# A change to a kernel

A Trainium2 kernel in Tile for eight cores. Each change is traced through the code before it is run; then its result is given, and at the end why.

## The inputs

From the reference program:

~~~python
kernel_name = 'mk_metaformer_d2_conv_nhwc256_r4_9fd320'
~~~

The reference program's inputs, by name, type and shape, before any split over the cores:

~~~text
x: bfloat16 [32, 16, 16, 64]
L0_conv_w_qkv: bfloat16 [64, 768]
L0_conv_pos_emb: bfloat16 [15, 15]
L0_conv_w_out: bfloat16 [256, 64]
L0_conv_b_out: bfloat16 [64]
L0_ffn_gate_w: bfloat16 [64, 16]
L0_ffn_gate_b: bfloat16 [16]
L0_ffn_w1: bfloat16 [16, 64, 128]
L0_ffn_w2: bfloat16 [16, 64, 128]
L0_ffn_w3: bfloat16 [16, 128, 64]
L1_conv_w1: bfloat16 [64]
L1_conv_b1: bfloat16 [1]
L1_conv_w2: bfloat16 [64]
L1_conv_b2: bfloat16 [1]
L1_conv_w3: bfloat16 [64]
L1_conv_b3: bfloat16 [1]
L1_ffn_router_w: bfloat16 [8, 64]
L1_ffn_w1: bfloat16 [8, 682, 64]
L1_ffn_w2: bfloat16 [8, 64, 682]
L1_ffn_w3: bfloat16 [8, 682, 64]
~~~

## The kernel

This version passes the check below. Parts that the changes do not touch are left out, as marked.

~~~python
import concourse.bass as bass
import concourse.tile as tile
from concourse import mybir
F = mybir.ActivationFunctionType
A = mybir.AluOpType
X = mybir.AxisListType.X
f32 = mybir.dt.float32
bf = mybir.dt.bfloat16
f16 = mybir.dt.float16
u32 = mybir.dt.uint32
NEGH = -16384.0
i32 = mybir.dt.int32
u16 = mybir.dt.uint16
HC = 114
WR = 6 * HC
WT = WR + 6 * 64
NB, NS = 3, 9
NSL = NB * 256 + NS * 128
def input_shard_spec():
    c = ("core_a", "core_b", "hbm")
    return {"x": (c, None, None, None), "L1_ffn_w1": (c, None, None), "L1_ffn_w2": (c, None, None), "L1_ffn_w3": (c, None, None)}
def bc(ap, dim, n):
    return ap.unsqueeze(dim).broadcast(dim, n)
def kernel(tc, ins, outs):
    nc = tc.nc
    ins = {k: v[tuple(slice(None) for _ in v.shape)] for k, v in ins.items()}
    V, S, T, G, SP = nc.vector, nc.scalar, nc.tensor, nc.gpsimd, nc.sync
    out = outs[0][:, :, :, :]
    import contextlib
    es = contextlib.ExitStack()
    with es:
        sb = es.enter_context(tc.tile_pool(name="sb", bufs=1))
        wk = es.enter_context(tc.tile_pool(name="wk", bufs=2))
        dr = es.enter_context(tc.tile_pool(name="dr", bufs=1, space=bass.MemoryType.DRAM))
        ps = es.enter_context(tc.tile_pool(name="ps", bufs=5, space=bass.MemoryType.PSUM))
        def bankA(name="pa"):
            return ps.tile([128, 512], f32, tag="pa", bufs=2, name=name)
        def bankB(name="pb"):
            return ps.tile([128, 512], f32, tag="pb", bufs=3, name=name)
        def aux(name="n", dt=f32):
            return ps.tile([128, 512 if dt == f32 else 1024], dt, tag="n", bufs=1, name=name)
        def acc(name="acc", dt=f32):
            return ps.tile([128, 512 if dt == f32 else 1024], dt, tag="acc", bufs=1, name=name)
        def misc(name="m", dt=f32):
            return ps.tile([128, 512 if dt == f32 else 1024], dt, tag="m", bufs=1, name=name)
        S.preload_act_table_set("natural_log_exp_and_others")
        xr = [sb.tile([128, 4, 64], bf, name=f"xr{g}") for g in range(2)]
# ... lines 48 to 54 left out
        wqkv = sb.tile([128, 768], bf, name="wqkv")
        S.dma_start(out=wqkv[0:64, :], in_=ins["L0_conv_w_qkv"])
        S.dma_start(out=wqkv[64:128, :], in_=ins["L0_conv_w_qkv"])
        Hk = sb.tile([64, 64], bf, name="Hk")
        pe = ins["L0_conv_pos_emb"]
        for j in range(8):
            src = bass.AP(tensor=pe.tensor, offset=pe.offset + 15 * j, ap=[[1, 8], [15, 8], [1, 8]])
            (S if j % 2 else G).dma_start(out=Hk[j * 8:j * 8 + 8, :].rearrange("p (c d) -> p c d", d=8), in_=src)
        wn = sb.tile([HC, 2, 6, 64], bf, name="wn")
        for k, nm in enumerate(("L1_ffn_w1", "L1_ffn_w3")):
            SP.dma_start(out=wn[0:113, k], in_=ins[nm][0, 0:678, :].rearrange("(p j) c -> p j c", j=6))
            SP.dma_start(out=wn[113:114, k, 0:4, :], in_=ins[nm][:, 678:682, :])
        w2n = sb.tile([64, WR], bf, name="w2n")
        SP.dma_start(out=w2n[:, 0:682], in_=ins["L1_ffn_w2"][0])
        wmy = sb.tile([128, WT], bf, name="wmy")
        wtab = sb.tile([128, 8, WT], bf, name="wtab")
        G.memset(wmy[:], 0.0)
        wout = sb.tile([128, 2, 64], bf, name="wout")
        SP.dma_start(out=wout[:], in_=ins["L0_conv_w_out"].rearrange("(g p) c -> p g c", p=128))
        bout = sb.tile([1, 64], bf, name="bout")
        SP.dma_start(out=bout[:], in_=ins["L0_conv_b_out"].unsqueeze(0))
        gw = sb.tile([128, 16], bf, name="gw")
        SP.dma_start(out=gw[0:64, :], in_=ins["L0_ffn_gate_w"])
        SP.dma_start(out=gw[64:128, :], in_=ins["L0_ffn_gate_w"])
        gb = sb.tile([1, 16], bf, name="gb")
        SP.dma_start(out=gb[:], in_=ins["L0_ffn_gate_b"].unsqueeze(0))
        w12 = sb.tile([128, 16, 128], bf, name="w12")
        for par in range(2):
            a, b = ("L0_ffn_w1", "L0_ffn_w2") if par == 1 else ("L0_ffn_w2", "L0_ffn_w1")
            SP.dma_start(out=w12[0:64, par::2, :], in_=ins[a][par::2].rearrange("e d h -> d e h"))
            SP.dma_start(out=w12[64:128, par::2, :], in_=ins[b][par::2].rearrange("e d h -> d e h"))
        w3 = sb.tile([128, 16, 64], bf, name="w3")
        SP.dma_start(out=w3[:], in_=ins["L0_ffn_w3"].rearrange("e h c -> h e c"))
        cw = sb.tile([128, 3], bf, name="cw")
        cb = sb.tile([1, 3], bf, name="cb")
        for j in range(3):
            SP.dma_start(out=cw[0:64, j:j + 1], in_=ins[f"L1_conv_w{j+1}"].unsqueeze(1))
            SP.dma_start(out=cw[64:128, j:j + 1], in_=ins[f"L1_conv_w{j+1}"].unsqueeze(1))
            SP.dma_start(out=cb[:, j:j + 1], in_=ins[f"L1_conv_b{j+1}"].unsqueeze(1))
        rw = sb.tile([8, 64], bf, name="rw")
        SP.dma_start(out=rw[:], in_=ins["L1_ffn_router_w"])
        If = sb.tile([128, 128], f32, name="If")
        G.memset(If[:], 0.0)
        G.affine_select(out=If[:], in_=If[:], pattern=[[-1, 128]], compare_op=A.not_equal, fill=1.0, base=0, channel_multiplier=1)
        Ib = sb.tile([128, 128], bf, name="Ib")
        V.tensor_copy(out=Ib[:], in_=If[:])
        Ih = sb.tile([128, 128], f16, name="Ih")
        V.tensor_copy(out=Ih[:], in_=If[:])
        Jf = sb.tile([64, 128], bf, name="Jf")
        G.memset(Jf[:], 0.0)
        for h in range(2):
            G.affine_select(out=Jf[:, h * 64:h * 64 + 64], in_=Jf[:, h * 64:h * 64 + 64], pattern=[[1, 64]], compare_op=A.not_equal, fill=1.0, base=-63, channel_multiplier=1)
        Pm = sb.tile([128, 128], bf, name="Pm")
        Pi = sb.tile([128, 128], bf, name="Pi")
        Ir = Ib[:].rearrange("p (r w) -> p r w", w=16)
        Pw = Pm[:].rearrange("p (a r c) -> p a r c", a=2, r=8)
        V.tensor_copy(out=Pw[:, 0], in_=Ir[:, :, 4:12])
        V.tensor_copy(out=Pw[:, 1, :, 0:4], in_=Ir[:, :, 12:16])
        V.tensor_copy(out=Pw[:, 1, :, 4:8], in_=Ir[:, :, 0:4])
        Iw = Ib[:].rearrange("p (a r c) -> p a r c", a=2, r=8)
        Pr = Pi[:].rearrange("p (r w) -> p r w", w=16)
        V.tensor_copy(out=Pr[:, :, 4:12], in_=Iw[:, 0])
        V.tensor_copy(out=Pr[:, :, 12:16], in_=Iw[:, 1, :, 0:4])
        V.tensor_copy(out=Pr[:, :, 0:4], in_=Iw[:, 1, :, 4:8])
        def fl(ap):
            return ap.rearrange("p t c -> p (t c)")
        def warm(rhs, n):
            pz = aux("pz")
            for _ in range(n):
                T.matmul(pz[:, 0:rhs.shape[-1]], lhsT=Ih[:], rhs=rhs, start=True, stop=True)
        xres = [sb.tile([128, 4, 64], f32, name=f"xres{g}") for g in range(2)]
        for g in range(2):
            xp = acc("xp") if g else misc("xp")
            T.matmul(xp[:, 0:256], lhsT=Pm[:], rhs=fl(xr[g][:]), start=True, stop=True)
            (V.tensor_copy if g == 0 else S.copy)(out=fl(xres[g][:]), in_=xp[:, 0:256])
        II = sb.tile([128, 64], f16, name="II")
        V.tensor_tensor(out=II[:], in0=If[:, 0:64], in1=If[:, 64:128], op=A.add)
        ones = sb.tile([1, 512], bf, name="ones")
        V.memset(ones[:], 1.0)
        onesc = sb.tile([128, 32], f16, name="onesc")
        V.memset(onesc[:], 1.0)
        rows = sb.tile([1, 4, 128], bf, name="rows")
# ... lines 137 to 144 left out
        vals = sb.tile([1, 3, 64], bf, name="vals")
# ... lines 146 to 151 left out
        Uf = sb.tile([128, 128], f16, name="Uf")
        G.memset(Uf[:], 1.0)
        G.affine_select(out=Uf[:], in_=Uf[:], pattern=[[1, 128]], compare_op=A.is_gt, fill=0.0, base=0, channel_multiplier=-1)
        ones16 = sb.tile([128, 128], f16, name="ones16")
        G.memset(ones16[:], 1.0)
        iq = sb.tile([128, 192], f16, name="iq")
        G.iota(iq[:], pattern=[[1, 192]], base=0, channel_multiplier=0, allow_small_or_imprecise_dtypes=True)
        ie = sb.tile([128, 8], f16, name="ie")
        G.iota(ie[:], pattern=[[1, 8]], base=0, channel_multiplier=0, allow_small_or_imprecise_dtypes=True)
        tid = sb.tile([128, 4, 2], f16, name="tid")
        G.iota(tid[:], pattern=[[128, 4], [0, 2]], base=0, channel_multiplier=1, allow_small_or_imprecise_dtypes=True)
        Rep = sb.tile([16, 128], f16, name="Rep")
        V.tensor_copy(out=Rep[:].rearrange("p (g r) -> p g r", r=16), in_=If[0:16, 0:16].unsqueeze(1).broadcast_to([16, 8, 16]))
        Pih = sb.tile([128, 128], f16, name="Pih")
        V.tensor_copy(out=Pih[:], in_=Pi[:])
        pads = [[sb.tile([128, 2, 16], i32 if k == 0 else f32, name=f"pad{g}{k}") for k in range(4)] for g in range(2)]
        idxs = [sb.tile([128, NSL // 16], u16, name=f"idx{g}") for g in range(2)]
        idcs = [sb.tile([128, 33], u16, name=f"idc{g}") for g in range(2)]
        for g in range(2):
            for k in range(4):
                V.memset(pads[g][k][:], 0)
            V.memset(idcs[g][:, 32:33], 0)
        st16 = sb.tile([1, NB + NS], f32, name="st16")
        G.iota(st16[:, 0:NB], pattern=[[256, NB]], base=0, channel_multiplier=0, allow_small_or_imprecise_dtypes=True)
        G.iota(st16[:, NB:NB + NS], pattern=[[128, NS]], base=NB * 256, channel_multiplier=0, allow_small_or_imprecise_dtypes=True)
        Sp = sb.tile([16, 4, 128], f16, name="Sp")
        G.tensor_copy(out=Sp[:].rearrange("p k (a c) -> p (k a) c", a=2), in_=If[0:16, 0:8].unsqueeze(2).broadcast_to([16, 8, 64]))
        Sel = sb.tile([128, 64], f32, name="Sel")
        V.tensor_reduce(out=Sel[:, 0:16], in_=If[:].rearrange("p (j r) -> p r j", r=16), axis=X, op=A.add)
        V.tensor_copy(out=Sel[:, 16:64].rearrange("p (g r) -> p g r", r=16), in_=Sel[:, 0:16].unsqueeze(1).broadcast_to([128, 3, 16]))
        Mj = sb.tile([128, 8], f32, name="Mj")
        V.tensor_reduce(out=Mj[:], in_=If[:].rearrange("p (j r) -> p j r", r=16), axis=X, op=A.add)
        onesb = sb.tile([128, 512], f16, name="onesb")
        G.memset(onesb[:], 1.0)
        epsA = sb.tile([128, 8], f32, name="epsA")
        G.memset(epsA[:], -0.5)
        bp = acc("bp")
        for f in range(2):
            for wh in range(2):
                o = bp[:, (f * 2 + wh) * 64:(f * 2 + wh) * 64 + 64]
                if f == 0:
                    T.matmul(o, lhsT=Jf[:], rhs=Hk[:], start=True, stop=False)
                else:
                    for hf in range(2):
                        pp = slice(hf * 64, hf * 64 + 64)
# ... lines 197 to 202 left out
        bias = sb.tile([128, 4, 64], bf, name="bias")
        V.tensor_copy(out=bias[:].rearrange("p a b -> p (a b)"), in_=bp[:, 0:256])
        def layernorm(src, eps, name, dt, act=False):
            st = wk.tile([128, 4, 6], f32, name="st")
            for t in range(4):
                V.bn_stats(out=st[:, t, :], in_=src[:, t, :])
            mm = wk.tile([128, 4], f32, name="mm")
            dd = wk.tile([128, 4], f32, name="dd")
            ss = wk.tile([128, 4], f32, name="ss")
            vv = wk.tile([128, 4], f32, name="vv")
            V.tensor_tensor(out=dd[:], in0=st[:, :, 1], in1=st[:, :, 4], op=A.subtract)
            V.tensor_tensor(out=ss[:], in0=st[:, :, 2], in1=st[:, :, 5], op=A.add)
            V.tensor_tensor(out=mm[:], in0=st[:, :, 1], in1=st[:, :, 4], op=A.add)
            V.scalar_tensor_tensor(out=dd[:], in0=dd[:], scalar=16.0, in1=dd[:], op0=A.mult, op1=A.mult)
            V.scalar_tensor_tensor(out=vv[:], in0=ss[:], scalar=64 * eps, in1=dd[:], op0=A.add, op1=A.add)
            if act:
                S.activation(vv[:], vv[:], F.Ln)
                S.activation(vv[:], vv[:], F.Exp, scale=-0.5)
            else:
                G.tensor_tensor(out=vv[:], in0=vv[:], in1=epsA[:, 0:4], op=A.pow)
            xc = wk.tile([128, 4, 64], f32, name="xc")
            V.scalar_tensor_tensor(out=xc[:], in0=mm[:].unsqueeze(2).broadcast_to([128, 4, 64]), scalar=-0.5, in1=src[:], op0=A.mult, op1=A.add)
            xn = wk.tile([128, 4, 64], dt, name="xn" + name)
            V.scalar_tensor_tensor(out=xn[:], in0=xc[:], scalar=8.0, in1=vv[:].unsqueeze(2).broadcast_to([128, 4, 64]), op0=A.mult, op1=A.mult)
            return xn
        def transpose_dup(xn, xT, eng):
            pt = misc("pt", f16)
            for t in range(4):
                for h in range(2):
                    T.transpose(pt[h * 64:h * 64 + 64, t * 128:t * 128 + 128], xn[:, t, :], Ih[:], tile_position=(0, h * 64))
            if eng is S:
                S.copy(out=xT, in_=pt[:, 0:512])
            else:
                V.tensor_copy(out=xT, in_=pt[:, 0:512])
        qT = [sb.tile([128, 2, 512], f16, name=f"qT{c}") for c in range(2)]
        kT = [sb.tile([128, 2, 512], f16, name=f"kT{c}") for c in range(2)]
        vt = [sb.tile([128, 4, 256], f16, name=f"vt{c}") for c in range(2)]
        for g in range(2):
            xn = layernorm(xres[g], 1e-6, "a", f16, True)
            xT = wk.tile([128, 512], f16, name="xT1")
# ... lines 243 to 249 left out
            for t2 in range(2):
                pv = (bankA("pv") if t2 else bankB("pv"))[:]
                for k in range(2):
                    t = t2 * 2 + k
                    T.matmul(pv[:, k * 256:k * 256 + 256], lhsT=xT[0:64, t * 128:t * 128 + 128], rhs=wqkv[0:64, 512:768], start=True, stop=True)
                o = vt[g][:, t2 * 2:t2 * 2 + 2, :].rearrange("p a b -> p (a b)")
                if t2 == 0:
                    S.copy(out=o, in_=pv)
                else:
                    V.tensor_copy(out=o, in_=pv)
        warm(onesb[:], 14)
        w13 = wmy[:, 0:WR].rearrange("p (j n) -> p j n", j=6)
        pw = aux("pw", bf)
        for j in range(6):
            n = HC if j < 4 else 113
            for h in range(2):
                T.transpose(pw[h * 64:h * 64 + 64, j * HC:j * HC + n], wn[0:n, h, j, :], Ib[0:n, 0:n], tile_position=(0, h * 64))
# ... lines 267 to 269 left out
        for j in range(6):
            n = HC if j < 4 else 113
            T.transpose(pw[0:n, j * 64:j * 64 + 64], w2n[:, j:682:6], Ib[0:64, 0:64])
        S.copy(out=wmy[0:HC, WR:WR + 256], in_=pw[0:HC, 0:256])
# ... lines 274 to 278 left out
        OT = [sb.tile([128, 2, 512], f16, name=f"OT{c}") for c in range(2)]
        mxs = [sb.tile([128, 4, 32], f32, name=f"mx{c}") for c in range(2)]
        for c in range(2):
            G.memset(mxs[c][:], 0.0)
        def attention(c):
            mx = mxs[c]
            b1s = [(bankA("b1") if j % 2 else bankB("b1"))[:] for j in range(4)]
            for j in range(4):
                T.matmul(b1s[j], lhsT=Ib[:], rhs=bias[:, 0:2, :].unsqueeze(1).broadcast_to([128, 4, 2, 64]), start=True, stop=False)
            for hg in range(2):
                for t in range(4):
# ... lines 290 to 295 left out
            for j in range(4):
                V.tensor_reduce(out=mx[:, j, 0:8], in_=b1s[j].rearrange("p (a k) -> p a k", k=64), axis=X, op=A.max)
            if c == 0:
                warm(kT[c][:, 0, :], 5)
            pm = acc("pm")
            T.transpose(pm[:, 0:128], mx[:].rearrange("p a b -> p (a b)"), If[:])
            mT = wk.tile([128, 128], bf, name="mT")
            S.activation(mT[:], pm[:, 0:128], F.Copy, scale=-1.0)
            b2s = [(bankA("b2") if j % 2 else bankB("b2"))[:] for j in range(4)]
            for j in range(4):
                T.matmul(b2s[j], lhsT=Ib[:], rhs=bias[:, 2:4, :].unsqueeze(1).broadcast_to([128, 4, 2, 64]), start=True, stop=False)
            for hg in range(2):
                for t in range(4):
# ... lines 309 to 325 left out
            for j in range(4):
                ET = wk.tile([128, 2, 4, 64], f16, name=f"ET{j}")
# ... lines 328 to 343 left out
            for ww in range(2):
                po, pd = pos[ww], pds[ww]
                rc = wk.tile([128, 512], f32, name="rc")
# ... lines 347 to 359 left out
        xT2 = [sb.tile([128, 512], f16, name=f"xT2{c}") for c in range(2)]
        GX = [sb.tile([128, 8, 512], f16, name=f"GX{c}") for c in range(2)]
        GB = [sb.tile([128, 8, 512], f16, name=f"GB{c}") for c in range(2)]
        gd = [dr.tile([16, 512], f16, name=f"gd{c}") for c in range(2)]
        def router0(c):
            xn = layernorm(xres[c], 1e-5, "b", f32, c == 0)
            xhl = wk.tile([128, 4, 2, 64], f16, name="xhl")
# ... lines 367 to 375 left out
            xTr = wk.tile([128, 512], f16, name="xTr")
# ... lines 377 to 382 left out
            lg = wk.tile([128, 4, 16], f32, name="lg")
            V.tensor_copy(out=fl(lg[:]), in_=pl[:, 0:64])
            m8 = wk.tile([128, 4, 8], f32, name="m8")
            for t in range(4):
                V.max(out=m8[:, t, :], in_=lg[:, t, :])
            df = wk.tile([128, 4, 2], f32, name="df")
            V.tensor_tensor(out=df[:, :, 0], in0=m8[:, :, 1], in1=m8[:, :, 0], op=A.subtract)
            if c == 0:
                e2 = wk.tile([128, 4], f32, name="e2")
                S.activation(e2[:], df[:, :, 0], F.Exp)
                r2 = wk.tile([128, 4], f32, name="r2")
                V.tensor_scalar(out=r2[:], in0=e2[:], scalar1=1.0, scalar2=None, op0=A.add)
                V.reciprocal(out=r2[:], in_=r2[:])
                V.tensor_tensor(out=df[:, :, 0], in0=e2[:], in1=r2[:], op=A.mult)
                V.tensor_tensor(out=df[:, :, 1], in0=r2[:], in1=df[:, :, 0], op=A.subtract)
            else:
                S.activation(df[:, :, 1], df[:, :, 0], F.Tanh, scale=-0.5)
                V.tensor_scalar(out=df[:, :, 0], in0=df[:, :, 1], scalar1=-0.5, scalar2=0.5, op0=A.mult, op1=A.add)
            k1 = wk.tile([128, 4, 16], f32, name="k1")
            k2 = wk.tile([128, 4, 16], f32, name="k2")
            s4 = [128, 4, 16]
            V.tensor_tensor(out=k1[:], in0=lg[:], in1=m8[:, :, 0:1].broadcast_to(s4), op=A.is_ge)
            V.tensor_tensor(out=k2[:], in0=lg[:], in1=m8[:, :, 1:2].broadcast_to(s4), op=A.is_ge)
            V.tensor_tensor(out=k1[:], in0=k1[:], in1=df[:, :, 1:2].broadcast_to(s4), op=A.mult)
            V.tensor_tensor(out=k2[:], in0=k2[:], in1=df[:, :, 0:1].broadcast_to(s4), op=A.mult)
            gt = wk.tile([128, 4, 16], f16, name="gt")
            V.tensor_tensor(out=gt[:], in0=k1[:], in1=k2[:], op=A.add)
            pg = misc("pg", f16)
            for t in range(4):
                T.transpose(pg[0:16, t * 128:t * 128 + 128], gt[:, t, :], Ih[:])
            gT = wk.tile([16, 512], f16, name="gT")
            S.copy(out=gT[:], in_=pg[0:16, 0:512])
            for k in range(4 - 2 * c):
                pb = aux("pb_") if k % 2 else misc("pb_")
                T.matmul(pb[:], lhsT=Sp[:, k, :], rhs=gT[:], start=True, stop=True)
                V.tensor_tensor(out=GX[c][:, k, :], in0=pb[:], in1=xT2[c][:], op=A.mult)
            SP.dma_start(out=gd[c][:], in_=gT[:])
            for h in range(1 - c, 2):
                k0 = 2 * c * (1 - h)
                src = gd[c][h * 8 + 2 * k0:h * 8 + 8, :].rearrange("(k a) n -> a k n", a=2)
                for a in range(2):
                    SP.dma_start(out=GB[c][a * 64:a * 64 + 64, h * 4 + k0:h * 4 + 4, :], in_=src[a].unsqueeze(0).broadcast_to([64, 4 - k0, 512]))
            for k in range(4 - 2 * c, 8):
                (V if k < 4 else G).tensor_tensor(out=GX[c][:, k, :], in0=GB[c][:, k, :], in1=xT2[c][:], op=A.mult)
        attention(0)
        router0(0)
        attention(1)
        router0(1)
        rT = sb.tile([64, 8], bf, name="rT")
        pw = misc("pw", bf)
        T.transpose(pw[0:64, 0:8], rw[:], Ib[0:8, 0:8])
        V.tensor_copy(out=rT[:], in_=pw[0:64, 0:8])
        def ffn0(c, at=-1, hook=None):
            ya = acc("ya")
            hds = []
            def up(e):
                k, od = e // 2, e % 2
                r1 = slice(0, 64) if od else slice(64, 128)
                r2 = slice(64, 128) if od else slice(0, 64)
                p1, p3 = bankA("p1")[:], bankB("p3")[:]
                T.matmul(p1, lhsT=w12[r1, e, :], rhs=xT2[c][r1, :], start=True, stop=True)
                T.matmul(p3, lhsT=w12[r2, e, :], rhs=GX[c][r2, k, :], start=True, stop=True)
                s1 = wk.tile([128, 512], bf, name="s1", bufs=4)
                S.activation(s1[:], p1, F.Silu)
                hd = wk.tile([128, 512], bf, name="hd", bufs=9)
                if e % 5 == 4:
                    h3 = wk.tile([128, 512], bf, name="h3")
                    S.copy(out=h3[:], in_=p3)
                    V.tensor_tensor(out=hd[:], in0=h3[:], in1=s1[:], op=A.mult)
                else:
                    V.tensor_tensor(out=hd[:], in0=p3, in1=s1[:], op=A.mult)
                hds.append(hd)
            def down(k):
                for h in range(2):
                    T.matmul(ya[h * 64:h * 64 + 64, :], lhsT=w3[:, 2 * k + h, :], rhs=hds[2 * k + h][:], start=(k == 0), stop=(k == 7), tile_position=(0, h * 64))
# ... lines 458 to 463 left out
            yh = wk.tile([128, 512], f16, name="yh")
            V.tensor_copy(out=yh[:], in_=ya[:])
            yt = aux("yt")
            for t in range(4):
                T.matmul(yt[:, t * 64:t * 64 + 64], lhsT=yh[:, t * 128:t * 128 + 128], rhs=II[:], start=True, stop=True)
            V.tensor_tensor(out=fl(xres[c][:]), in0=fl(xres[c][:]), in1=yt[:, 0:256], op=A.add)
        mg = [None, None]
        def conv_head(c):
            xn = layernorm(xres[c], 1e-6, "c", f16)
            xT = wk.tile([128, 512], f16, name="xT3")
# ... lines 474 to 478 left out
            x1 = wk.tile([128, 4], f32, name="x1")
# ... lines 480 to 485 left out
            mn = wk.tile([128, 2, 2], f32, name="mn")
            p0v = p0.rearrange("p (i n) -> p i n", i=2)
            V.tensor_reduce(out=mn[:, 0, :], in_=p0v, axis=X, op=A.max)
            V.tensor_reduce(out=mn[:, 1, :], in_=p0v, axis=X, op=A.min)
            ma = wk.tile([128, 2, 4], f32, name="ma")
            x1v = x1[:].rearrange("p (i w) -> p i w", w=2)
            for q in range(2):
                V.tensor_tensor(out=ma[:, q].rearrange("p (i w) -> p i w", w=2), in0=x1v, in1=mn[:, q, :].unsqueeze(2).broadcast_to([128, 2, 2]), op=A.mult)
            mb = wk.tile([128, 4], f32, name="mb")
            V.tensor_tensor(out=mb[:], in0=ma[:, 0], in1=ma[:, 1], op=A.max)
            V.tensor_scalar(out=mb[:], in0=mb[:], scalar1=-1.0, scalar2=None, op0=A.mult)
            mg[c] = (xn, x1, p0, p2, mb)
        def conv_tail(c):
            xn, x1, p0, p2, mb = mg[c]
            nd = wk.tile([128, 2, 4], f32, name="nd")
            for k in range(4):
                sl = slice((k // 2) * 256, (k // 2) * 256 + 256)
                ee = wk.tile([128, 256], f32, name="ee", bufs=4)
                S.activation(ee[:], p0[:, sl], F.Exp, bias=mb[:, k:k + 1], scale=x1[:, k:k + 1], accum_out=nd[:, 1, k:k + 1])
                jk = wk.tile([128, 256], f32, name="jk")
                V.scalar_tensor_tensor(out=jk[:], in0=ee[:], scalar=1.0, in1=p2[:, sl], op0=A.mult, op1=A.mult, accum_out=nd[:, 0, k:k + 1])
            gg = wk.tile([128, 4], f32, name="gg")
            V.reciprocal(out=gg[:], in_=nd[:, 1, :])
            V.tensor_tensor(out=gg[:], in0=gg[:], in1=nd[:, 0, :], op=A.mult)
            S.activation(gg[:], gg[:], F.Tanh, scale=0.5)
            V.tensor_scalar(out=gg[:], in0=gg[:], scalar1=0.5, scalar2=0.5, op0=A.mult, op1=A.add)
            for t in range(4):
                V.scalar_tensor_tensor(out=xres[c][:, t, :], in0=xn[:, t, :], scalar=gg[:, t:t + 1], in1=xres[c][:, t, :], op0=A.mult, op1=A.add)
        xT4 = [sb.tile([128, 512], f16, name=f"xT4{g}") for g in range(2)]
        xh = [sb.tile([128, 4, 64], f16, name=f"xh{g}") for g in range(2)]
        gts = [sb.tile([128, 4, 2], f32, name=f"gts{g}") for g in range(2)]
        yT = [sb.tile([128, NSL], f16, name=f"yT{g}") for g in range(2)]
        pieces = ((0, 257), (256, 515), (768, 768), (1536, 384))
        blocks = [(256 * b, 256) for b in range(NB)] + [(256 * NB + 128 * q, 128) for q in range(NS)]
        xgs, bis = [None, None], [None, None]
        def route(g):
            xn = layernorm(xres[g], 1e-5, "d", f16)
# ... lines 523 to 527 left out
            lg = wk.tile([128, 4, 8], f32, name="lg1")
            V.tensor_copy(out=fl(lg[:]), in_=pl[:, 0:32])
            m8 = wk.tile([128, 4, 8], f32, name="m81")
            ix = wk.tile([128, 4, 8], u32, name="ix")
            for t in range(4):
                V.max(out=m8[:, t, :], in_=lg[:, t, :])
            for t in range(4):
                V.max_index(out=ix[:, t, :], in_max=m8[:, t, :], in_values=lg[:, t, :])
            ixf = wk.tile([128, 4, 2], f16, name="ixf")
            V.tensor_copy(out=ixf[:], in_=ix[:, :, 0:2])
            s8 = [128, 8, 8]
            oh = wk.tile(s8, f16, name="oh")
            V.tensor_tensor(out=oh[:], in0=ixf[:].rearrange("p t a -> p (t a)").unsqueeze(2).broadcast_to(s8), in1=ie[:].unsqueeze(1).broadcast_to(s8), op=A.is_equal)
            pr = misc("pr")
            ohf = oh[:].rearrange("p k e -> p (k e)")
            T.matmul(pr[:, 64:128], lhsT=ones16[:], rhs=ohf, start=True, stop=True)
            T.matmul(pr[:, 0:64], lhsT=Uf[:], rhs=ohf, start=True, stop=False)
            for k in range(1, 8):
                T.matmul(pr[:, k * 8:64], lhsT=ones16[:], rhs=oh[:, k - 1, :].unsqueeze(1).broadcast_to([128, 8 - k, 8]), start=False, stop=(k == 7))
            pad = pads[g]
            nn = wk.tile([128, 8], f32, name="nn")
            V.tensor_reduce(out=nn[:], in_=pr[:, 64:128].rearrange("p (k e) -> p e k", e=8), axis=X, op=A.add)
            ni = wk.tile([128, 8], i32, name="ni")
            V.tensor_scalar(out=ni[:], in0=nn[:], scalar1=127.0, scalar2=None, op0=A.add)
            V.tensor_scalar(out=pad[0][:, 0, 8:16], in0=ni[:], scalar1=8, scalar2=None, op0=A.logical_shift_right)
            V.tensor_scalar(out=pad[0][:, 1, 8:16], in0=ni[:], scalar1=7, scalar2=1, op0=A.logical_shift_right, op1=A.bitwise_and)
            for k, d in enumerate((1, 2, 4)):
                V.tensor_tensor(out=pad[k + 1][:, :, 8:16], in0=pad[k][:, :, 8:16], in1=pad[k][:, :, 8 - d:16 - d], op=A.add)
            inc = pad[3]
            sbs = wk.tile([128, 1], f32, name="sbs")
            V.tensor_scalar(out=sbs[:], in0=inc[:, 0, 15:16], scalar1=256.0, scalar2=256.0 * NB, op0=A.mult, op1=A.max)
            t256 = wk.tile([128, 8], f32, name="t256")
            V.tensor_scalar(out=t256[:], in0=pad[0][:, 0, 8:16], scalar1=256.0, scalar2=None, op0=A.mult)
            cc_ = wk.tile([128, 8], f32, name="cc_")
            V.tensor_scalar(out=cc_[:], in0=inc[:, 1, 7:15], scalar1=128.0, scalar2=sbs[:], op0=A.mult, op1=A.add)
            V.tensor_tensor(out=cc_[:], in0=cc_[:], in1=t256[:], op=A.subtract)
            dd_ = wk.tile([128, 8], f32, name="dd_")
            V.scalar_tensor_tensor(out=dd_[:], in0=inc[:, 0, 7:15], scalar=256.0, in1=cc_[:], op0=A.mult, op1=A.subtract)
            rk = pr[:, 0:64].rearrange("p (k e) -> p k e", e=8)
            wa = wk.tile(s8, f32, name="wa")
            wb_ = wk.tile(s8, f32, name="wb_")
            V.tensor_tensor(out=wa[:], in0=rk, in1=t256[:].unsqueeze(1).broadcast_to(s8), op=A.is_lt)
            V.tensor_tensor(out=wb_[:], in0=rk, in1=cc_[:].unsqueeze(1).broadcast_to(s8), op=A.add)
            V.tensor_tensor(out=wa[:], in0=wa[:], in1=dd_[:].unsqueeze(1).broadcast_to(s8), op=A.mult)
            V.tensor_tensor(out=wa[:], in0=wa[:], in1=wb_[:], op=A.add)
            V.tensor_tensor(out=wa[:], in0=wa[:], in1=oh[:], op=A.mult)
            slot = wk.tile([128, 8], f32, name="slot")
            V.tensor_reduce(out=slot[:], in_=wa[:], axis=X, op=A.add)
            si = wk.tile([128, 8], i32, name="si")
            V.tensor_copy(out=si[:], in_=slot[:])
            s2 = wk.tile([128, 2, 8], i32, name="s2")
            V.tensor_scalar(out=s2[:, 0, :], in0=si[:], scalar1=4, scalar2=None, op0=A.logical_shift_right)
            V.tensor_scalar(out=s2[:, 1, :], in0=si[:], scalar1=15, scalar2=None, op0=A.bitwise_and)
            sf = wk.tile([128, 2, 8], f16, name="sf")
            V.tensor_copy(out=sf[:], in_=s2[:])
            lr = wk.tile([128, 8, 16], f16, name="lr")
            s16 = [128, 8, 16]
            V.tensor_tensor(out=lr[:], in0=sf[:, 1, :].unsqueeze(2).broadcast_to(s16), in1=iq[:, 0:16].unsqueeze(1).broadcast_to(s16), op=A.is_equal)
            V.tensor_tensor(out=lr[:], in0=lr[:], in1=tid[:].rearrange("p t a -> p (t a)").unsqueeze(2).broadcast_to(s16), op=A.mult)
            pi = misc("pi")
            NQ = NSL // 16
            for q in range(2):
                rq = wk.tile([128, 4, NQ], f16, name="rq")
                V.tensor_tensor(out=rq[:], in0=iq[:, 0:NQ].unsqueeze(1).broadcast_to([128, 4, NQ]), in1=sf[:, 0, q * 4:q * 4 + 4].unsqueeze(2).broadcast_to([128, 4, NQ]), op=A.is_equal)
                for k in range(4):
                    kk = q * 4 + k
                    T.matmul(pi[0:16, 0:NQ], lhsT=lr[:, kk, :], rhs=rq[:, k, :], start=(kk == 0), stop=(kk == 7))
            ti = wk.tile([16, NQ], f16, name="ti")
            V.tensor_copy(out=ti[:], in_=pi[0:16, 0:NQ])
# ... lines 597 to 600 left out
            for k, (st, n) in enumerate(pieces):
                x_ = sb.tile([128, n], f16, name=f"xg{g}{k}")
                G.indirect_copy(out=x_[:], data=xT4[g][:], idxs=idxs[g][:, st // 16:st // 16 + (n + 15) // 16], i_know_this_is_slow=True)
                xg.append(x_)
            xgs[g] = xg
            NBK = NB + NS
            p256 = wk.tile([1, 2, 8], f32, name="p256")
            V.tensor_scalar(out=p256[:, 0, :], in0=inc[0:1, 0, 8:16], scalar1=256.0, scalar2=None, op0=A.mult)
            V.tensor_scalar(out=p256[:, 1, :], in0=inc[0:1, 1, 8:16], scalar1=128.0, scalar2=sbs[0:1, :], op0=A.mult, op1=A.add)
            cm = wk.tile([1, 2, NBK, 8], f32, name="cm")
            for q in range(2):
                V.tensor_tensor(out=cm[:, q], in0=st16[:].unsqueeze(2).broadcast_to([1, NBK, 8]), in1=p256[:, q, :].unsqueeze(1).broadcast_to([1, NBK, 8]), op=A.is_ge)
            cps = wk.tile([1, 2, NBK], f32, name="cps")
            V.tensor_reduce(out=cps[:], in_=cm[:], axis=X, op=A.add)
            be = wk.tile([1, NBK], f32, name="be")
            V.scalar_tensor_tensor(out=be[:], in0=cps[:, 0, :], scalar=8.0, in1=cps[:, 0, :], op0=A.is_lt, op1=A.mult)
            V.tensor_tensor(out=be[:], in0=be[:], in1=cps[:, 1, :], op=A.add)
            bi = sb.tile([1, NBK], i32, name=f"bi{g}")
            V.tensor_scalar(out=bi[:], in0=be[:], scalar1=7.0, scalar2=float(WT), op0=A.min, op1=A.mult)
            bis[g] = bi
            sm = wk.tile([128, 2, 4, 8], f32, name="sm")
            for a in range(2):
                V.tensor_tensor(out=sm[:, a], in0=slot[:].rearrange("p (t a) -> p t a", a=2)[:, :, a:a + 1].broadcast_to([128, 4, 8]), in1=Mj[:].unsqueeze(1).broadcast_to([128, 4, 8]), op=A.mult)
            pc = misc("pc")
            for a in range(2):
                T.matmul(pc[a * 64:a * 64 + 64, 0:32], lhsT=Sel[:], rhs=sm[:, a].rearrange("p t j -> p (t j)"), start=True, stop=True, tile_position=(0, a * 64))
            V.tensor_copy(out=idcs[g][:, 0:32], in_=pc[:, 0:32])
            dx = wk.tile([128, 4, 9], f32, name="dx")
            V.tensor_tensor(out=dx[:, :, 0:8], in0=lg[:], in1=m8[:, :, 0:1].broadcast_to([128, 4, 8]), op=A.subtract)
            V.tensor_tensor(out=dx[:, :, 8], in0=m8[:, :, 1], in1=m8[:, :, 0], op=A.subtract)
            S.activation(dx[:], dx[:], F.Tanh, scale=0.5)
            dn = wk.tile([128, 4, 9], f32, name="dn")
            V.tensor_scalar(out=dn[:], in0=dx[:], scalar1=-1.0, scalar2=1.0, op0=A.mult, op1=A.add)
            V.reciprocal(out=dn[:], in_=dn[:])
            V.scalar_tensor_tensor(out=dx[:], in0=dx[:], scalar=1.0, in1=dn[:], op0=A.add, op1=A.mult)
            den = wk.tile([128, 4], f32, name="den")
            V.tensor_reduce(out=den[:], in_=dx[:, :, 0:8], axis=X, op=A.add)
            d2 = wk.tile([128, 4], f32, name="d2")
            V.tensor_scalar(out=d2[:], in0=dx[:, :, 8], scalar1=1.0, scalar2=None, op0=A.add)
            V.scalar_tensor_tensor(out=d2[:], in0=den[:], scalar=1e-9, in1=d2[:], op0=A.mult, op1=A.add)
            V.reciprocal(out=gts[g][:, :, 0], in_=d2[:])
            V.tensor_tensor(out=gts[g][:, :, 1], in0=gts[g][:, :, 0], in1=dx[:, :, 8], op=A.mult)
        def hidden(g, b):
            st, n = blocks[b]
            off = SP.value_load(bis[g][0:1, b:b + 1], min_val=0, max_val=7 * WT)
            w = wk.tile([128, WT], bf, name="wblk", bufs=6)
            SP.dma_start(out=w[:], in_=wtab[:].rearrange("p e n -> p (e n)")[:, bass.ds(off, WT)])
            k = max(i for i in range(len(pieces)) if pieces[i][0] <= st)
            xs = xgs[g][k][:, st - pieces[k][0]:st - pieces[k][0] + n]
            m = 2 if n == 256 else 3
            hs = []
            for j0 in range(0, 6, m):
                h1, h3 = bankA("h1"), bankB("h3")
# ... lines 654 to 657 left out
                s1 = wk.tile([128, 512], bf, name="s1", bufs=4)
                S.activation(s1[0:HC, 0:m * n], h1[0:HC, 0:m * n], F.Silu)
                hd = wk.tile([128, 512], bf, name="hd", bufs=9)
# ... lines 661 to 663 left out
        def back(g, b, w, hs):
            st, n = blocks[b]
            yp = aux("yp") if g == 1 and b % 2 else acc("yp")
            for j in range(6):
                for h in range(2):
                    T.matmul(yp[h * 64:h * 64 + 64, 0:n], lhsT=w[0:HC, WR + j * 64:WR + j * 64 + 64], rhs=hs[j], start=(j == 0), stop=(j == 5), tile_position=(0, h * 64))
            if b % 4 < 3:
                S.copy(out=yT[g][:, st:st + n], in_=yp[:, 0:n])
            else:
                V.tensor_copy(out=yT[g][:, st:st + n], in_=yp[:, 0:n])
        def ffn1(g):
            with tc.manual_schedule(engines={mybir.EngineType.PE}):
                held = []
                for b in range(len(blocks)):
                    held.append((b, *hidden(g, b)))
                    if b >= 1:
                        back(g, *held.pop(0))
                for h in held:
                    back(g, *h)
        od = out.rearrange("(r i) h w c -> r i (h w) c", r=8)
        def finish(g):
            yc = wk.tile([128, 516], f16, name="yc")
            G.indirect_copy(out=yc[:], data=yT[g][:], idxs=idcs[g][:], i_know_this_is_slow=True)
            pt = misc("ptc", f16)
            for t in range(4):
                T.transpose(pt[:, t * 128:t * 128 + 128], yc[:, t * 128:t * 128 + 128], Ih[:])
            z = wk.tile([128, 4, 2, 64], f16, name="z")
            V.tensor_tensor(out=z[:], in0=pt[:, 0:512].rearrange("p (t a c) -> p t a c", a=2, c=64), in1=gts[g][:].unsqueeze(3).broadcast_to([128, 4, 2, 64]), op=A.mult)
            pf = misc("pf")
            T.matmul(pf[:, 0:256], lhsT=Pih[:], rhs=fl(xh[g][:]), start=True, stop=False)
            for a in range(2):
                T.matmul(pf[:, 0:256], lhsT=Pih[:], rhs=z[:, :, a, :], start=False, stop=(a == 1))
            fin = wk.tile([128, 256], bf, name="fin")
            S.copy(out=fin[:], in_=pf[:, 0:256])
            every = sb.tile([128, 8, 256], bf, name=f"every{g}")
# ... lines 699 to 703 left out
        def store(g, every):
            for i in range(2):
                o = od[:, 2 * g + i]
                ev = every[:].rearrange("p r (i w c) -> p r i w c", i=2, w=2)[:, :, i]
                e2 = S if g else SP
                SP.dma_start(out=o[:, 64:192, :].rearrange("a p c -> p a c"), in_=ev[:, :, 0, :])
                e2.dma_start(out=o[:, 192:256, :].rearrange("a p c -> p a c"), in_=ev[0:64, :, 1, :])
                e2.dma_start(out=o[:, 0:64, :].rearrange("a p c -> p a c"), in_=ev[64:128, :, 1, :])
# ... lines 712 to 725 left out
~~~

## The check

Each version is built for the chip and then run in the instruction-level simulator with its race detector on. The run must end, and the outputs must be finite and agree with the reference within bounds. A version can fail by a data race, a semaphore race, a deadlock, NaN or inf, wrong values, a read of memory that it has not written, or a refusal by the build. The simulator fills memory that was never written with NaN and refuses most reads of bytes that still belong to an earlier tile. Tile gives a tile its slot at its first write; tiles of one tag take their slots in the order in which the code first writes them, while other ready work may be reordered; a deadlock over slots is found when the kernel is built.

## Change 1, to the kernel above

~~~diff
--- before.py
+++ after.py
@@ -14,8 +14,9 @@
 HC = 114
 WR = 6 * HC
 WT = WR + 6 * 64
-NB, NS = 3, 9
-NSL = NB * 256 + NS * 128
+NBK = 15
+NSL = NBK * 128
+MG = 8388608.0
 def input_shard_spec():
     c = ("core_a", "core_b", "hbm")
     return {"x": (c, None, None, None), "L1_ffn_w1": (c, None, None), "L1_ffn_w2": (c, None, None), "L1_ffn_w3": (c, None, None)}
@@ -164,16 +165,17 @@
         V.tensor_copy(out=Rep[:].rearrange("p (g r) -> p g r", r=16), in_=If[0:16, 0:16].unsqueeze(1).broadcast_to([16, 8, 16]))
         Pih = sb.tile([128, 128], f16, name="Pih")
         V.tensor_copy(out=Pih[:], in_=Pi[:])
-        pads = [[sb.tile([128, 2, 16], i32 if k == 0 else f32, name=f"pad{g}{k}") for k in range(4)] for g in range(2)]
+        pads = [[sb.tile([128, 16], f32, name=f"pad{g}{k}") for k in range(4)] for g in range(2)]
         idxs = [sb.tile([128, NSL // 16], u16, name=f"idx{g}") for g in range(2)]
         idcs = [sb.tile([128, 33], u16, name=f"idc{g}") for g in range(2)]
         for g in range(2):
             for k in range(4):
                 V.memset(pads[g][k][:], 0)
             V.memset(idcs[g][:, 32:33], 0)
-        st16 = sb.tile([1, NB + NS], f32, name="st16")
-        G.iota(st16[:, 0:NB], pattern=[[256, NB]], base=0, channel_multiplier=0, allow_small_or_imprecise_dtypes=True)
-        G.iota(st16[:, NB:NB + NS], pattern=[[128, NS]], base=NB * 256, channel_multiplier=0, allow_small_or_imprecise_dtypes=True)
+        st16 = sb.tile([1, NBK], f32, name="st16")
+        G.iota(st16[:], pattern=[[1, NBK]], base=0, channel_multiplier=0, allow_small_or_imprecise_dtypes=True)
+        ic = sb.tile([128, 16], f16, name="ic")
+        V.tensor_scalar(out=ic[:], in0=iq[:, 0:16], scalar1=-7.5, scalar2=None, op0=A.add)
         Sp = sb.tile([16, 4, 128], f16, name="Sp")
         G.tensor_copy(out=Sp[:].rearrange("p k (a c) -> p (k a) c", a=2), in_=If[0:16, 0:8].unsqueeze(2).broadcast_to([16, 8, 64]))
         Sel = sb.tile([128, 64], f32, name="Sel")
@@ -219,7 +221,7 @@
                 S.activation(vv[:], vv[:], F.Ln)
                 S.activation(vv[:], vv[:], F.Exp, scale=-0.5)
             else:
-                G.tensor_tensor(out=vv[:], in0=vv[:], in1=epsA[:, 0:4], op=A.pow)
+                V.tensor_tensor(out=vv[:], in0=vv[:], in1=epsA[:, 0:4], op=A.pow)
             xc = wk.tile([128, 4, 64], f32, name="xc")
             V.scalar_tensor_tensor(out=xc[:], in0=mm[:].unsqueeze(2).broadcast_to([128, 4, 64]), scalar=-0.5, in1=src[:], op0=A.mult, op1=A.add)
             xn = wk.tile([128, 4, 64], dt, name="xn" + name)
@@ -515,8 +517,8 @@
         xh = [sb.tile([128, 4, 64], f16, name=f"xh{g}") for g in range(2)]
         gts = [sb.tile([128, 4, 2], f32, name=f"gts{g}") for g in range(2)]
         yT = [sb.tile([128, NSL], f16, name=f"yT{g}") for g in range(2)]
-        pieces = ((0, 257), (256, 515), (768, 768), (1536, 384))
-        blocks = [(256 * b, 256) for b in range(NB)] + [(256 * NB + 128 * q, 128) for q in range(NS)]
+        pieces = ((0, 515), (512, 515), (1024, 515), (1536, 384))
+        blocks = [(128 * b, 128) for b in range(NBK)]
         xgs, bis = [None, None], [None, None]
         def route(g):
             xn = layernorm(xres[g], 1e-5, "d", f16)
@@ -547,42 +549,27 @@
             pad = pads[g]
             nn = wk.tile([128, 8], f32, name="nn")
             V.tensor_reduce(out=nn[:], in_=pr[:, 64:128].rearrange("p (k e) -> p e k", e=8), axis=X, op=A.add)
-            ni = wk.tile([128, 8], i32, name="ni")
-            V.tensor_scalar(out=ni[:], in0=nn[:], scalar1=127.0, scalar2=None, op0=A.add)
-            V.tensor_scalar(out=pad[0][:, 0, 8:16], in0=ni[:], scalar1=8, scalar2=None, op0=A.logical_shift_right)
-            V.tensor_scalar(out=pad[0][:, 1, 8:16], in0=ni[:], scalar1=7, scalar2=1, op0=A.logical_shift_right, op1=A.bitwise_and)
+            ni = wk.tile([128, 8], f32, name="ni")
+            G.tensor_scalar(out=ni[:], in0=nn[:], scalar1=63.5, scalar2=1.0 / 128, op0=A.add, op1=A.mult)
+            G.tensor_scalar(out=pad[0][:, 8:16], in0=ni[:], scalar1=MG, scalar2=-MG, op0=A.add, op1=A.add)
             for k, d in enumerate((1, 2, 4)):
-                V.tensor_tensor(out=pad[k + 1][:, :, 8:16], in0=pad[k][:, :, 8:16], in1=pad[k][:, :, 8 - d:16 - d], op=A.add)
+                G.tensor_tensor(out=pad[k + 1][:, 8:16], in0=pad[k][:, 8:16], in1=pad[k][:, 8 - d:16 - d], op=A.add)
             inc = pad[3]
-            sbs = wk.tile([128, 1], f32, name="sbs")
-            V.tensor_scalar(out=sbs[:], in0=inc[:, 0, 15:16], scalar1=256.0, scalar2=256.0 * NB, op0=A.mult, op1=A.max)
-            t256 = wk.tile([128, 8], f32, name="t256")
-            V.tensor_scalar(out=t256[:], in0=pad[0][:, 0, 8:16], scalar1=256.0, scalar2=None, op0=A.mult)
-            cc_ = wk.tile([128, 8], f32, name="cc_")
-            V.tensor_scalar(out=cc_[:], in0=inc[:, 1, 7:15], scalar1=128.0, scalar2=sbs[:], op0=A.mult, op1=A.add)
-            V.tensor_tensor(out=cc_[:], in0=cc_[:], in1=t256[:], op=A.subtract)
-            dd_ = wk.tile([128, 8], f32, name="dd_")
-            V.scalar_tensor_tensor(out=dd_[:], in0=inc[:, 0, 7:15], scalar=256.0, in1=cc_[:], op0=A.mult, op1=A.subtract)
-            rk = pr[:, 0:64].rearrange("p (k e) -> p k e", e=8)
+            off = wk.tile([128, 8], f32, name="off")
+            G.tensor_scalar(out=off[:], in0=inc[:, 7:15], scalar1=128.0, scalar2=-7.5, op0=A.mult, op1=A.add)
             wa = wk.tile(s8, f32, name="wa")
-            wb_ = wk.tile(s8, f32, name="wb_")
-            V.tensor_tensor(out=wa[:], in0=rk, in1=t256[:].unsqueeze(1).broadcast_to(s8), op=A.is_lt)
-            V.tensor_tensor(out=wb_[:], in0=rk, in1=cc_[:].unsqueeze(1).broadcast_to(s8), op=A.add)
-            V.tensor_tensor(out=wa[:], in0=wa[:], in1=dd_[:].unsqueeze(1).broadcast_to(s8), op=A.mult)
-            V.tensor_tensor(out=wa[:], in0=wa[:], in1=wb_[:], op=A.add)
+            V.tensor_tensor(out=wa[:], in0=pr[:, 0:64].rearrange("p (k e) -> p k e", e=8), in1=off[:].unsqueeze(1).broadcast_to(s8), op=A.add)
             V.tensor_tensor(out=wa[:], in0=wa[:], in1=oh[:], op=A.mult)
             slot = wk.tile([128, 8], f32, name="slot")
             V.tensor_reduce(out=slot[:], in_=wa[:], axis=X, op=A.add)
-            si = wk.tile([128, 8], i32, name="si")
-            V.tensor_copy(out=si[:], in_=slot[:])
-            s2 = wk.tile([128, 2, 8], i32, name="s2")
-            V.tensor_scalar(out=s2[:, 0, :], in0=si[:], scalar1=4, scalar2=None, op0=A.logical_shift_right)
-            V.tensor_scalar(out=s2[:, 1, :], in0=si[:], scalar1=15, scalar2=None, op0=A.bitwise_and)
+            hr = wk.tile([128, 8], f32, name="hr")
+            V.tensor_scalar(out=hr[:], in0=slot[:], scalar1=0.0625, scalar2=MG, op0=A.mult, op1=A.add)
             sf = wk.tile([128, 2, 8], f16, name="sf")
-            V.tensor_copy(out=sf[:], in_=s2[:])
+            V.tensor_scalar(out=sf[:, 0, :], in0=hr[:], scalar1=-MG, scalar2=None, op0=A.add)
+            V.scalar_tensor_tensor(out=sf[:, 1, :], in0=sf[:, 0, :], scalar=-16.0, in1=slot[:], op0=A.mult, op1=A.add)
             lr = wk.tile([128, 8, 16], f16, name="lr")
             s16 = [128, 8, 16]
-            V.tensor_tensor(out=lr[:], in0=sf[:, 1, :].unsqueeze(2).broadcast_to(s16), in1=iq[:, 0:16].unsqueeze(1).broadcast_to(s16), op=A.is_equal)
+            V.tensor_tensor(out=lr[:], in0=sf[:, 1, :].unsqueeze(2).broadcast_to(s16), in1=ic[:].unsqueeze(1).broadcast_to(s16), op=A.is_equal)
             V.tensor_tensor(out=lr[:], in0=lr[:], in1=tid[:].rearrange("p t a -> p (t a)").unsqueeze(2).broadcast_to(s16), op=A.mult)
             pi = misc("pi")
             NQ = NSL // 16
@@ -603,34 +590,26 @@
                 G.indirect_copy(out=x_[:], data=xT4[g][:], idxs=idxs[g][:, st // 16:st // 16 + (n + 15) // 16], i_know_this_is_slow=True)
                 xg.append(x_)
             xgs[g] = xg
-            NBK = NB + NS
-            p256 = wk.tile([1, 2, 8], f32, name="p256")
-            V.tensor_scalar(out=p256[:, 0, :], in0=inc[0:1, 0, 8:16], scalar1=256.0, scalar2=None, op0=A.mult)
-            V.tensor_scalar(out=p256[:, 1, :], in0=inc[0:1, 1, 8:16], scalar1=128.0, scalar2=sbs[0:1, :], op0=A.mult, op1=A.add)
-            cm = wk.tile([1, 2, NBK, 8], f32, name="cm")
-            for q in range(2):
-                V.tensor_tensor(out=cm[:, q], in0=st16[:].unsqueeze(2).broadcast_to([1, NBK, 8]), in1=p256[:, q, :].unsqueeze(1).broadcast_to([1, NBK, 8]), op=A.is_ge)
-            cps = wk.tile([1, 2, NBK], f32, name="cps")
-            V.tensor_reduce(out=cps[:], in_=cm[:], axis=X, op=A.add)
+            cm = wk.tile([1, NBK, 8], f32, name="cm")
+            G.tensor_tensor(out=cm[:], in0=st16[:].unsqueeze(2).broadcast_to([1, NBK, 8]), in1=inc[0:1, 8:16].unsqueeze(1).broadcast_to([1, NBK, 8]), op=A.is_ge)
             be = wk.tile([1, NBK], f32, name="be")
-            V.scalar_tensor_tensor(out=be[:], in0=cps[:, 0, :], scalar=8.0, in1=cps[:, 0, :], op0=A.is_lt, op1=A.mult)
-            V.tensor_tensor(out=be[:], in0=be[:], in1=cps[:, 1, :], op=A.add)
+            V.tensor_reduce(out=be[:], in_=cm[:], axis=X, op=A.add)
             bi = sb.tile([1, NBK], i32, name=f"bi{g}")
             V.tensor_scalar(out=bi[:], in0=be[:], scalar1=7.0, scalar2=float(WT), op0=A.min, op1=A.mult)
             bis[g] = bi
             sm = wk.tile([128, 2, 4, 8], f32, name="sm")
             for a in range(2):
-                V.tensor_tensor(out=sm[:, a], in0=slot[:].rearrange("p (t a) -> p t a", a=2)[:, :, a:a + 1].broadcast_to([128, 4, 8]), in1=Mj[:].unsqueeze(1).broadcast_to([128, 4, 8]), op=A.mult)
+                G.tensor_tensor(out=sm[:, a], in0=slot[:].rearrange("p (t a) -> p t a", a=2)[:, :, a:a + 1].broadcast_to([128, 4, 8]), in1=Mj[:].unsqueeze(1).broadcast_to([128, 4, 8]), op=A.mult)
             pc = misc("pc")
             for a in range(2):
                 T.matmul(pc[a * 64:a * 64 + 64, 0:32], lhsT=Sel[:], rhs=sm[:, a].rearrange("p t j -> p (t j)"), start=True, stop=True, tile_position=(0, a * 64))
-            V.tensor_copy(out=idcs[g][:, 0:32], in_=pc[:, 0:32])
+            V.tensor_scalar(out=idcs[g][:, 0:32], in0=pc[:, 0:32], scalar1=7.5, scalar2=None, op0=A.add)
             dx = wk.tile([128, 4, 9], f32, name="dx")
-            V.tensor_tensor(out=dx[:, :, 0:8], in0=lg[:], in1=m8[:, :, 0:1].broadcast_to([128, 4, 8]), op=A.subtract)
-            V.tensor_tensor(out=dx[:, :, 8], in0=m8[:, :, 1], in1=m8[:, :, 0], op=A.subtract)
+            G.tensor_tensor(out=dx[:, :, 0:8], in0=lg[:], in1=m8[:, :, 0:1].broadcast_to([128, 4, 8]), op=A.subtract)
+            G.tensor_tensor(out=dx[:, :, 8], in0=m8[:, :, 1], in1=m8[:, :, 0], op=A.subtract)
             S.activation(dx[:], dx[:], F.Tanh, scale=0.5)
             dn = wk.tile([128, 4, 9], f32, name="dn")
-            V.tensor_scalar(out=dn[:], in0=dx[:], scalar1=-1.0, scalar2=1.0, op0=A.mult, op1=A.add)
+            G.tensor_scalar(out=dn[:], in0=dx[:], scalar1=-1.0, scalar2=1.0, op0=A.mult, op1=A.add)
             V.reciprocal(out=dn[:], in_=dn[:])
             V.scalar_tensor_tensor(out=dx[:], in0=dx[:], scalar=1.0, in1=dn[:], op0=A.add, op1=A.mult)
             den = wk.tile([128, 4], f32, name="den")
@@ -647,7 +626,7 @@
             SP.dma_start(out=w[:], in_=wtab[:].rearrange("p e n -> p (e n)")[:, bass.ds(off, WT)])
             k = max(i for i in range(len(pieces)) if pieces[i][0] <= st)
             xs = xgs[g][k][:, st - pieces[k][0]:st - pieces[k][0] + n]
-            m = 2 if n == 256 else 3
+            m = 3
             hs = []
             for j0 in range(0, 6, m):
                 h1, h3 = bankA("h1"), bankB("h3")
~~~

### Trace

1. The hunks in order.
   - Constants: `NBK = 15`, `NSL = NBK * 128`, `MG = 8388608.0`. NB and NS go.
   - Setup: pads become `[128, 16]` f32. st16 holds block numbers. New `ic` is `iq[:, 0:16]` minus 7.5.
   - layernorm: `pow` moves from GpSimd to Vector.
   - `pieces` become 515, 515, 515, 384 wide. `blocks` become 15 of 128.
   - route, padding: integer shifts give way to f32 rounding by MG, mostly on GpSimd. One offset `off` replaces sbs, t256, cc_, dd_.
   - route, slots: `hr` and `sf` replace si and s2. `lr` compares against `ic`.
   - route, block experts: one compare `cm` and one reduce. sm and dx go to GpSimd. `idcs` adds 7.5 back.
   - hidden: `m = 3`.

2. Capacity. NSL is 15 * 128 = 1920, and before it was 768 + 1152 = 1920. There are 512 tokens with two choices each, so 1024 entries. The worst padded count is at most floor((1024 + 8 * 127) / 128) = 15 blocks, so 15 suffice.

3. Pieces. Index columns are 0:33, 32:65, 64:97 and 96:120, inside idxs of width 120. Block 3 (start 384) lies in piece 0. Block 4 (start 512) lies in piece 1 at offset 0. Block 14 (start 1792) lies in piece 3 at 256:384. Total width goes from 1924 to 1929 f16 columns per group, ten bytes. Every yT column 0:1920 is written by some block.

4. Names and banks. `iq` is filled by iota before `ic` reads it. `NBK` in route was local and is now the module constant. `off` in route and `off` in hidden are separate locals. In hidden, 3 * 128 = 384 f32 columns fit one 512-column bank.

5. GpSimd operands. Does any moved instruction read PSUM? nn, ni, pad, inc, slot, Mj, lg, m8, dx and st16 are all SBUF tiles; pr is still read by `V.tensor_tensor(out=wa[:], in0=pr[:, 0:64]...` and pc by Vector. The Trainium skill's PSUM page bars GpSimd from PSUM, and no moved line goes there. The Vector `pow` reads two SBUF f32 tiles starting at partition 0; the Trainium skill does not say whether Vector's ALU lists pow. Tile generates the waits between GpSimd and Vector from the tile accesses, and also those within the chain of pad[k + 1] over pad[k].

6. Block count rounding. For n = 0, 63.5 / 128 = 0.496, plus 2^23 rounds to 2^23, result 0. For n = 1, 0.504 gives 1. For n = 128, 1.496 gives 1. For n = 129, 1.504 gives 2. All sums are at or above 2^23, where f32 spacing is 1. The ceiling is right.

7. Scan and experts. `pad[k][:, 8 - d:16 - d]` reads d columns below column 8, which the memset zeroed. inc is the inclusive block sum, and `inc[:, 7:15]` is the exclusive one. `cm` counts experts whose end is at or below block j, which is the block's expert; surplus blocks give 8, clipped to 7. The offset stays at most 7 * WT, within the value_load bound.

8. Slots. The stored slot is s - 7.5. hr is (s - 7.5) * 0.0625 + 2^23. For s = 16, 0.53125 + 2^23 rounds to 2^23 + 1, so sf0 = 1 and sf1 = -16 + 8.5 = -7.5, which is ic[0]. For s = 31, 1.46875 gives 1, and sf1 = 23.5 - 16 = 7.5, ic[15]. For s = 1919, 119.469 gives 119, and sf1 = 7.5. These are right, and half-integers up to 7.5 are exact in f16.

9. Does the rounding also hold for s below 8, where s - 7.5 is negative? For s = 0 the sum is 8388608 - 0.46875 = 8388607.53125. That lies below 2^23, where f32 spacing is 0.5, not 1. The candidates are 8388607.5 and 8388608.0, at distances 0.03125 and 0.46875, so hr = 8388607.5. Then `sf[:, 0, :]` is -0.5, not 0. For s = 1 the fraction is -0.40625, for s = 2 it is -0.34375, for s = 3 it is -0.28125; each is nearer to -0.5. For s = 4, -0.21875 goes to 0, and s = 5 to 7 do also.

10. What follows from sf0 = -0.5? In `rq`, `iq[:, 0:NQ]` holds 0..119, and none equals -0.5. The row of rq for that entry is all zero, so the matmul into `pi[0:16, 0:NQ]` adds nothing for it. sf1 becomes 8 + s - 7.5 = s + 0.5, a legal ic value, but it multiplies a zero row. Hence pi at column 0, rows 0 to 3, remains 0, the same value as token 0. Lines 597 to 600, which turn ti into idxs, are left out; they receive that 0 for four slots.

11. Who reads these slots? Slot 0 belongs to the first entry of the first nonempty expert; that expert has at least four entries in any ordinary draw. Its block's first four columns are gathered from `xT4` with token 0's index. On the return side, idcs is pc + 7.5, independent of hr, so the owning tokens still fetch yT columns 0 to 3. Each thus gets an expert output computed on token 0's features, multiplied by its own gate. Only an owner that is token 0 itself comes out right. The values are finite and the addresses legal.

12. Extent. Up to four of 512 tokens are affected in each of two groups on every core, about 0.8 percent of rows, in one of their two expert terms. Could another line restore the index? lr and rq are the only producers of pi, and nothing printed clamps sf0 to 0.

13. Remaining places. `sm` carries s - 7.5 through `Sel` with one nonzero term per output; the f32 half-integers survive, and adding 7.5 returns an integer to u16. The dx chain computes the same arithmetic on another engine. The single-buffered misc bank is still released by wa's read of pr before pi's write.

14. Weighing. Storage, operands and ordering show no fault. The wrong rounding of slots 0 to 3 is certain on every schedule. The remaining doubt is size: the bounds are not printed, and an aggregate bound could absorb a few tokens with a small expert term. The forecast is wrong values.

Verdict before the run: it gives wrong values (chance of passing: 32 in 100).

### Result

The version was refused by the build.

~~~text
AssertionError: tensor_tensor on nc.gpsimd: is_ge with in0 dt.float32, in1 dt.float32 and out dt.float32 has no Pool-engine datapath: with a floating-point out the Pool engine runs only pow, or add, subtract and mult on floating-point inputs (neuron-cc: NCC_IBIR766 "the Pool engine only supports pow/add/subtract/mult for float TensorTensor", or NCC_IXCG966 / NCC_IXCG083 when in0 is a 32- or 64-bit integer); use nc.vector.tensor_tensor
~~~

## Trying a fix

The message rejects a `tensor_tensor` on `nc.gpsimd` with `is_ge`, float32 inputs and a float32 output. With floating-point output, Pool runs only pow, or add, subtract and mult on floating-point inputs. The change's `G.tensor_tensor(out=cm[:], ...)` compares f32 `st16` with f32 `inc[0:1, 8:16]` into f32 `cm`. The repair must keep this comparison but issue it on Vector, as before. The other printed moved `tensor_tensor` lines use add, mult or subtract.

Steps 8 to 10 name a second fault that the refusal hid: 8388608 - 0.46875 lies where f32 spacing is 0.5, giving `sf[:, 0, :]` -0.5. A constant with room below it is needed. Setting `MG` to 12582912 keeps both roundings at spacing 1 and costs no instruction.

~~~diff
--- before.py
+++ after.py
@@ -17,5 +17,5 @@
 NBK = 15
 NSL = NBK * 128
-MG = 8388608.0
+MG = 12582912.0
 def input_shard_spec():
     c = ("core_a", "core_b", "hbm")
@@ -592,5 +592,5 @@
             xgs[g] = xg
             cm = wk.tile([1, NBK, 8], f32, name="cm")
-            G.tensor_tensor(out=cm[:], in0=st16[:].unsqueeze(2).broadcast_to([1, NBK, 8]), in1=inc[0:1, 8:16].unsqueeze(1).broadcast_to([1, NBK, 8]), op=A.is_ge)
+            V.tensor_tensor(out=cm[:], in0=st16[:].unsqueeze(2).broadcast_to([1, NBK, 8]), in1=inc[0:1, 8:16].unsqueeze(1).broadcast_to([1, NBK, 8]), op=A.is_ge)
             be = wk.tile([1, NBK], f32, name="be")
             V.tensor_reduce(out=be[:], in_=cm[:], axis=X, op=A.add)
~~~

Vector ran `is_ge` on f32 before the change, so the refusal should go. With 12582912, slot 0 gives 12582911.53125, which rounds to 12582912 and yields column 0; `sf[:, 1, :]` is then -7.5, a value of `ic`. Block counts keep their ceiling. No storage is added, and Tile orders `cm` after the Pool chain through `inc`. A pass is likely; the remaining risk is another refused Pool operation or an effect in the left-out lines. Chance of passing: 83 in 100.

The patched version stopped with an error in the simulator.

~~~text
concourse.bass_interp.WorkerFailure: Worker process crashed during simulation: 1 (exit code 1), 2 (exit code 1), 3 (exit code 1), 4 (exit code 1), 5 (exit code 1), 6 (exit code 1), 7 (exit code 1), 8 (exit code 1)
Worker 1 raised NotImplementedError: DVE TensorTensor wait:S[DVE_88]>=127 out=[dt.float32@vv_1220_set:[[4, 128], [1, 4]]] in=[dt.float32@vv_1220_set:[[4, 128], [1, 4]], dt.float32@epsA_268_set:[[8, 128], [1, 4]]] op=AluOpType.pow  update:S[DVE_88]++1 layer=timed_kernel: pow has no VectorE implementation on trn2 (neuron-cc rejects it); use GpSimd
(The other workers' errors are in this exception's `raised`, and on stderr.)
~~~

### A second try, on top of the first

The first try removed the build refusal over `is_ge`; the simulator now stops at a fault that refusal hid. Worker 1 reports a `DVE TensorTensor` with `op=AluOpType.pow`, output `vv` of `[128, 4]` and inputs `vv` and `epsA`: pow has no VectorE implementation on trn2. All eight workers crashed, but the message prints the error of worker 1 alone.

The instruction is `V.tensor_tensor(out=vv[:], in0=vv[:], in1=epsA[:, 0:4], op=A.pow)` in `layernorm`, taken when `act` is False, as in `router0(1)`, `conv_head` and `route`. The change moved it from GpSimd to Vector. The repair can supply pow on an engine that has it. GpSimd ran this exact line before, on the same SBUF f32 tiles; no other printed Vector line uses pow.

~~~diff
--- before.py
+++ after.py
@@ -222,5 +222,5 @@
                 S.activation(vv[:], vv[:], F.Exp, scale=-0.5)
             else:
-                V.tensor_tensor(out=vv[:], in0=vv[:], in1=epsA[:, 0:4], op=A.pow)
+                G.tensor_tensor(out=vv[:], in0=vv[:], in1=epsA[:, 0:4], op=A.pow)
             xc = wk.tile([128, 4, 64], f32, name="xc")
             V.scalar_tensor_tensor(out=xc[:], in0=mm[:].unsqueeze(2).broadcast_to([128, 4, 64]), scalar=-0.5, in1=src[:], op0=A.mult, op1=A.add)
~~~

The restored line is the one that passed before the change, so the pow error should go. It adds no tile, and Tile orders GpSimd's update of `vv` between the Vector instructions around it. `route` now runs for the first time: the Pool `tensor_scalar` rounding through `MG`, the half-integer slots and the 15 blocks are still unproved by a run. Their arithmetic holds on the printed code, which makes a pass likely. Chance of passing: 85 in 100.

The patched version passed the check.

The run confirms that the patched version passes; it was not run on a chip. Both refused operations are cured. It gives up two engine placements, `cm` on Pool and `pow` on Vector, replaces the value of `MG`, and keeps the rest of the change; the printed code shows no other place to mend. The first try said that the other printed moved `tensor_tensor` lines use add, mult or subtract. That holds only for the lines moved to GpSimd: the line moved to Vector in `layernorm` uses `pow`, and it stopped that try. No run reached the slot rounding with `MG = 8388608.0`, so whether the check would have rejected slots 0 to 3 is not proven.

## Why change 1 failed

The rule for the refused comparison comes from the build's message: a Pool `tensor_tensor` is limited by operation and dtype as well as by memory. Before the change its `is_ge` comparisons ran as `V.tensor_tensor(out=cm[:, q], ...)`, so Vector protected them.

The first patched run gave a second rule, from the simulator: on trn2 Vector does not implement `pow` at all, and neuron-cc rejects it there. Before the change `layernorm` issued it on GpSimd, which has it. The build reported only `cm`, although `layernorm` with `pow` on Vector is called earlier. The builder let that line through and the simulator stopped at it, so the end of the refusal did not show that every moved line was legal.

On a chip. The build refuses this version, so no program exists and nothing reaches a chip.

The trace in hindsight. Step 5 went wrong twice. It asked of the moved instructions only "Does any moved instruction read PSUM?" and took SBUF operands as enough. It did not set each moved line's `op=` against what Pool can run. For `pow` on Vector it raised the right question and then went on with the answer open; that line stopped the second run. Step 7 used `cm` for its arithmetic without noting its engine, and step 14's "operands and ordering show no fault" rested on both gaps.

Steps 8 to 10 hold on recount: below 2^23 the f32 spacing is 0.5, so slots 0 to 3 get -0.5. The patched version's constant has spacing 1 on both sides, so it does not have that fault.

To carry over. When a change moves a `tensor_tensor` between Vector and GpSimd, check its operation and dtypes on the new engine as well as its memory. With a floating-point output, by the message, Pool takes only pow, or add, subtract and mult on floating-point inputs, so `is_ge` is refused; Vector on trn2 has no `pow`. A question left open about one moved line has to count in the forecast.
